# A change to a kernel

A Trainium2 kernel in raw Bass. Each change is traced through the code before it is run; then its result is given, and at the end why.

## The inputs

The reference program's inputs, by name, type and shape:

~~~text
L0_attn_x: float32 [32, 256, 128]
L0_attn_W_qkv: float32 [384, 128]
L0_attn_W_out: float32 [128, 128]
L0_ffn_wqkv: float32 [2, 128, 1536]
L0_ffn_q_scale: float32 [2, 64]
L0_ffn_k_scale: float32 [2, 64]
L0_ffn_wo: float32 [2, 512, 128]
L0_ffn_ln_g: float32 [2, 128]
L0_ffn_ln_b: float32 [2, 128]
L0_ffn_w1: float32 [2, 128, 682]
L0_ffn_b1: float32 [2, 682]
L0_ffn_w2: float32 [2, 341, 128]
L0_ffn_b2: float32 [2, 128]
~~~

## The kernel

This version passes the check below. Parts that the changes do not touch are left out, as marked.

~~~python
import numpy as np
from contextlib import ExitStack
import concourse.bass as bass
from concourse import mybir
F32 = mybir.dt.float32
F32R = mybir.dt.float32r
BF16 = mybir.dt.bfloat16
ALU = mybir.AluOpType
ACT = mybir.ActivationFunctionType
AX = mybir.AxisListType
SEQS, T, D = 32, 256, 128
TILES = T // 128
EPS = 1e-5
MASKED = -1e30
HA, DA = 16, 8
CHUNKS = HA // 4
SCALE_A = float(np.float32(1.0) / np.sqrt(np.float32(DA)))
HB, DB, WINDOW = 8, 64, 64
# ... lines 19 to 23 left out
def live(seq):
    return not isinstance(seq, int) or 0 <= seq < SEQS
def count(seq, per_seq, unit=0):
    return seq * per_seq + unit + 1
def landed(seq, parity):
    return seq * 8 + (16 - 8 * parity)
def masked_max(nc, neg_max, scores, mask):
    return nc.vector.tensor_tensor_reduce(out=scores, in0=scores, in1=mask, scale=-1.0, scalar=-MASKED, op0=ALU.add,
                                          op1=ALU.min, accum_out=neg_max)
def build(nc, t, out):
    with ExitStack() as ctx:
        def sb(name, shape, dt=F32):
            return ctx.enter_context(nc.sbuf_tensor(name, shape, dt))
        quad = ctx.enter_context(nc.psum_tensor("quad", [128, 4, 512], F32))
        banks = [quad[:, i, :] for i in range(4)]
        banks += [ctx.enter_context(nc.psum_tensor(f"bank{i}", [128, 512], F32)) for i in range(4, 8)]
        m = dict(
            xa=sb("xa", [128, SEQS * TILES, D]),
            z=sb("z", [128, SEQS * TILES, D]),
            ident=sb("ident", [128, 128]),
# ... lines 44 to 50 stand in the diff
        constants(nc, ctx, t, window, mlp)
        with nc.Fori(0, DEPTH) as layer:
            window_stage(nc, t, m, quad, banks, window, layer)
            mlp_stage(nc, t, m, banks, mlp, layer, out)
def constants(nc, ctx, t, window, mlp):
    loaded = ctx.enter_context(nc.semaphore("const_loaded"))
    names = ("rope", "head_sum", "mask_q", "mask_k", "head_row")
    with nc.Block() as block:
        @block.sync
        def _(sp):
            for name in names:
                sp.dma_start(window[name][:], t["b_" + name]).then_inc(loaded, 16)
            sp.wait_ge(loaded, 16 * len(names))
        @block.vector
        def _(dve):
            nc.vector.memset(window["hT"][64:128, 0:1], 0.0)
            dve.wait_ge(loaded, 16 * len(names))
# ... lines 68 to 74 stand in the diff
            return ctx.enter_context(nc.sbuf_tensor("a_" + name, shape, dt))
        def sem(name):
            return ctx.enter_context(nc.semaphore("a_" + name))
        w_qk = sb("w_qk", [128, 4, 128])
        w_v = sb("w_v", [128, 128])
# ... lines 80 to 86 stand in the diff
        sel = sb("sel", [128, 2, 2, CHUNKS, 128], F32R)
        ones = sb("ones", [128, 32])
        xn = sb("xn", [128, TILES, D])
# ... lines 90 to 100 left out
        qk = sb("qk", [128, 2, T])
        qk_hi = sb("qk_hi", [128, 2, T], F32R)
# ... lines 103 to 109 stand in the diff
        neg_maxT = [sb(f"neg_maxT{i}", [3 * HA, T], BF16) for i in range(2)]
        probs = sb("probs", [128, 8, 384])
# ... lines 112 to 117 stand in the diff
        x_in = [sem("x_in0"), sem("x_in1")]
        const_set = sem("const_set")
# ... lines 120 to 130 left out
        z_set = sem("z_set")
        xT_mm = sem("xT_mm")
        xT_set = sem("xT_set")
        qk_mm = sem("qk_mm")
        swap_mm = sem("swap_mm")
        v_mm = sem("v_mm")
# ... lines 137 to 144 left out
        s_mm = sem("s_mm")
        max_set = sem("max_set")
        m_step = sem("m_step")
        mT_mm = sem("mT_mm")
        mT_set = sem("mT_set")
        p_mm = sem("p_mm")
        mx_mm = sem("mx_mm")
        mx_set = sem("mx_set")
        p_exp = sem("p_exp")
# ... lines 154 to 164 left out
        LAG = 6
        def e_head(p, k):
            return (p - 1, k - LAG) if k >= LAG else (p - 2, 16 - LAG + k)
# ... lines 168 to 180 left out
        def _(sp):
            for name, dst in (("ident", ident[:]), ("identb", identb[:])):
                sp.dma_start(dst, t[name]).then_inc(const_in, 16)
            for name, dst in (("w_qk", w_qk[:]), ("w_v", w_v[:]), ("w_out", w_out[:]), ("rope_c", rope_c[:]),
                              ("rope_s", rope_s[:]), ("mask_q", mask_q[:]), ("max_rows", max_rows[:]), ("k_ones", k_ones[:]),
                              ("sel", sel_raw[:])):
                sp.dma_start(dst, t["a_" + name]).then_inc(const_in, 16)
            for s in range(2):
                sp.dma_start(xa[:, rows(s), :], x_tiles[s]).then_inc(x_in[s], 16)
            with sp.Fori(1, SEQS // 2) as i:
                for par in range(2):
                    s = i * 2 + par
                    sp.wait_ge(x_in[par], landed(s - 2, par))
                    sp.dma_start(xa[:, rows(s), :], x_tiles[bass.ds(s, 1)].rearrange("n p t d -> p (n t) d")).then_inc(x_in[par], 16)
        @block.gpsimd
        def _(pool):
            nc.gpsimd.memset(v[0][:], 0.0).then_inc(const_set, 1)
            nc.gpsimd.memset(v[1][:], 0.0).then_inc(const_set, 1)
# ... lines 199 to 205 stand in the diff
                                        base=0, channel_multiplier=-1).then_inc(p_set, 1)
            def norm_apply(s, dst, mv, rs, centred, dst_sem):
                wide = [128, TILES, D]
                pool.sem_inc(pool_held, 1)
                nc.gpsimd.tensor_tensor(dst, xa[:, rows(s), :], mv[:, :, 0:1].broadcast_to(wide), ALU.subtract).then_inc(centred, 1)
                pool.wait_ge(centred, count(s, 1))
                pool.sem_inc(pool_held, 1)
                nc.gpsimd.tensor_tensor(dst, dst, rs[:].unsqueeze(2).broadcast_to(wide), ALU.mult).then_inc(dst_sem, 1)
# ... lines 214 to 247 left out
        def _(pe):
# ... lines 249 to 251 left out
            def transpose_x(s):
# ... lines 253 to 257 left out
                for i in range(TILES):
                    last = nc.tensor.transpose(bank_7[:, i * 128:(i + 1) * 128], xn[:, i, :], ident[:])
                last.then_inc(xT_mm, 1)
            def project_qk(s, par):
# ... lines 262 to 264 left out
                for i in range(2):
                    last = nc.tensor.matmul(bank_6[:, i * T:(i + 1) * T], w_qk[:, i, :], xT[par][:], start=True, stop=True)
                last.then_inc(qk_mm, 1)
            def project_swapped(s, par):
                for i in range(2):
                    last = nc.tensor.matmul(bank_7[:, i * T:(i + 1) * T], w_qk[:, 2 + i, :], xT[par][:], start=True, stop=True)
                last.then_inc(swap_mm, 1)
            def project_v(s, par):
# ... lines 273 to 276 left out
                for i in range(TILES):
                    last = nc.tensor.matmul(bank_7[:, i * 128:(i + 1) * 128], xT[par][:, i * 128:(i + 1) * 128], w_v[:],
                                            start=True, stop=True)
                last.then_inc(v_mm, 1)
            def spread(s, c):
# ... lines 282 to 290 left out
                for i in range(2):
                    dst = bank_6[:, i * T:(i + 1) * T]
# ... lines 293 to 318 stand in the diff
                else:
                    pe.wait_ge(mx_set, count(s, 2, 0))
                for i in range(2):
                    last = nc.tensor.matmul(bank_m[:, i * T:(i + 1) * T], max_rows[:, 2 * pair + i, :], neg_maxT[par][:],
                                            start=True, stop=True)
                last.then_inc(mx_mm, 1)
            def weigh(s, c, par):
# ... lines 326 to 330 left out
                for half in range(2):
                    for kt in range(2):
                        for j in range(4):
# ... lines 334 to 337 left out
                            last = nc.tensor.matmul(dst, lhs, src, start=(kt == 0), stop=(kt == 1), skip_group_check=True)
                last.then_inc(o_mm, 1)
            def transpose_max(s):
# ... lines 341 to 346 left out
                for i in range(2):
                    last = nc.tensor.transpose(partsT[0:3 * HA, i * 128:(i + 1) * 128], parts[:, i, :], identb[:])
                last.then_inc(mT_mm, 1)
            def project_out(s, i):
# ... lines 351 to 353 left out
                elif live(s + 1):
                    pe.wait_ge(mx_set, count(s + 1, 2, 1))
                elif live(s - 1):
                    pe.wait_ge(xa_set, count(s - 1, 1))
                for c in range(CHUNKS):
                    last = nc.tensor.matmul(bank_m[:, i * 128:(i + 1) * 128], oT[:, c, i * 128:(i + 1) * 128],
                                            w_out[:, c, :], start=(c == 0), stop=(c == CHUNKS - 1))
# ... lines 361 to 371 stand in the diff
                        spread(p + 1, 0)
                    if k == 12 and live(p - 1):
# ... lines 374 to 393 left out
        def _(dve):
            dve.wait_ge(const_in, 16 * N_CONST)
            nc.vector.tensor_copy(sel[:].rearrange("p a b c n -> p (a b c n)"), sel_raw[:]).then_inc(sel_set, 1)
            def norm_stats(s, st, mv, st_sem, mv_sem, done):
# ... lines 398 to 404 left out
                for i in range(TILES):
                    dve.wait_ge(st_sem, count(s, 2, i))
# ... lines 407 to 424 stand in the diff
                nc.vector.tensor_tensor(rest2[:], rest1[:], parts[:, :, HA:2 * HA], ALU.subtract).then_inc(m_step, 1)
                dve.wait_ge(m_step, count(s, 5, 3))
                nc.vector.tensor_copy(parts[:, :, 2 * HA:3 * HA], rest2[:]).then_inc(m_step, 1)
            def set_max(s, par):
# ... lines 429 to 431 left out
                nc.vector.tensor_copy(neg_maxT[par][:], partsT[0:3 * HA, :]).then_inc(mT_set, 1)
            def add_max(s, pair, par):
                dve.wait_ge(mx_mm, count(s, 2, pair))
                q = slots[par][:, 2 * pair:2 * pair + 2, 0, :]
                nc.vector.tensor_tensor(q, q.bitcast(F32), bank_m[:].rearrange("p (a t) -> p a t", a=2), ALU.add).then_inc(mx_set, 1)
            def normalize(s, c):
# ... lines 438 to 440 left out
                nc.vector.tensor_tensor(oT[:, c, :], bank_o[:, 0:T], inv_den[:], ALU.mult).then_inc(oT_set, 1)
            def period(p, par):
                for k in range(16):
                    if k == 3 and live(p - 1):
# ... lines 445 to 451 stand in the diff
                    if k == 6 and live(p + 1):
                        dve.wait_ge(qk_mm, count(p + 1, 1))
                        if live(p):
                            dve.wait_ge(qk_set, count(p, 1))
                        nc.vector.tensor_tensor(rot_c[:], bank_6[:].rearrange("p (a t) -> p a t", a=2), rope_c[:],
                                                ALU.mult).then_inc(rot_c_set, 1)
                    if k == 7 and live(p + 1):
                        dve.wait_ge(swap_mm, count(p + 1, 1))
                        nc.vector.tensor_tensor(rot_s[:], bank_7[:].rearrange("p (a t) -> p a t", a=2), rope_s[:],
                                                ALU.mult).then_inc(rot_s_set, 1)
# ... lines 462 to 477 left out
        def _(act):
            nc.scalar.preload_act_table_set("natural_log_exp_and_others")
            act.wait_ge(const_set, 4)
            def rsqrt_var(s, mv, lv, rs, mv_sem, lv_sem, rs_sem, used):
# ... lines 482 to 485 left out
                act.wait_ge(lv_sem, count(s, 1))
                if live(s - 1):
# ... lines 488 to 497 stand in the diff
                    act.wait_ge(invd_set, count(s, 4, c - 1))
                nc.scalar.activation(log_den[:], bank_o[:, T:2 * T], ACT.Ln).then_inc(logd_set, 1)
                act.wait_ge(logd_set, count(s, 4, c))
                if c > 0 or live(s - 1):
                    act.wait_ge(oT_set, count(s, 4, c - 1))
                nc.scalar.activation(inv_den[:], log_den[:], ACT.Exp, scale=-1.0).then_inc(invd_set, 1)
# ... lines 504 to 517 stand in the diff
                    if k == 13 and live(p + 1):
                        set_slots(p + 1, 0, 1 - par)
                    if k == 14 and live(p):
                        act.wait_ge(v_mm, count(p, 1))
# ... lines 522 to 545 left out
def window_stage(nc, t, m, quad, banks, w, layer):
    z, ident, identb = m["z"], m["ident"], m["identb"]
# ... lines 548 to 550 left out
    s_ = w["sems"]
    def count(seq, per_seq, unit=0):
        return (layer * SEQS + seq) * per_seq + unit + 1
# ... lines 554 to 561 left out
    def rows(seq):
        return bass.ds(seq * TILES, TILES) if not isinstance(seq, int) else slice(seq * TILES, seq * TILES + TILES)
    UNITS = ("q heads 0-3", "k heads 0-3", "q heads 4-7", "k heads 4-7")
    with nc.Block() as block:
        @block.sync
        def _(sp):
            for name in ("w_qk", "w_v", "w_o", "scales"):
                sp.dma_start(g[name] if name in ("w_qk", "w_v") else g[name][:], t["b_" + name][bass.ds(layer, 1)].rearrange("l p n -> p (l n)")).then_inc(s_["w_in"], 16)
            def period(p, par):
                s = p + 1
                if live(s):
                    sp.wait_ge(s_["rnorm"], count(s, 1))
# ... lines 574 to 581 stand in the diff
            def add_halves(s, u):
                pool.wait_ge(s_["rot"], count(s, 8, 2 * u + 1))
                if live(s - 1):
                    pool.wait_ge(s_["normed"], count(s - 1, 4, u))
                for half in range(2):
                    nc.gpsimd.tensor_tensor(g["unit"][u][:, half, :], g["rot_c"][u % 2][:, half, :],
                                            g["rot_s"][u % 2][:, 1 - half, :], ALU.add).then_inc(s_["summed"], 1)
            def period(p, par):
                if live(p + 2):
                    if live(p + 1):
                        pool.wait_ge(s_["hT_mm"], count(p + 1, 1))
                    pool.sem_inc(s_["pool_held"], 1)
                    nc.gpsimd.tensor_copy(g["z_in"][:], z[:, rows(p + 2), :]).then_inc(s_["z_in"], 1)
# ... lines 595 to 597 left out
                if live(p + 2):
                    pool.wait_ge(s_["hT_hi"], count(p + 2, 1))
                    if live(p):
                        pool.wait_ge(s_["v_mm"], count(p, 2, 1))
                    nc.gpsimd.tensor_tensor(g["hT_lo"][par][:], g["hT"][:], g["hT_hi"][par][:].bitcast(F32),
                                            ALU.subtract).then_inc(s_["hT_lo"], 1)
# ... lines 604 to 607 left out
        def _(pe):
            pe.wait_ge(s_["w_in"], 64 * (layer + 1))
# ... lines 610 to 621 stand in the diff
            def project_qk(s, u, par):
                if u == 0:
                    pe.wait_ge(s_["hT_lo"], count(s, 1))
                if u > 0 or live(s - 1):
                    pe.wait_ge(s_["rot"], count(s, 8, 2 * u - 1))
                for half in range(2):
                    dst, c = bank_6[:, half * T:(half + 1) * T], slice((2 * u + half) * 128, (2 * u + half + 1) * 128)
                    nc.tensor.matmul(dst, g["w_qk_hi"][:, c], g["hT_hi"][par][:], start=True, stop=False)
                    nc.tensor.matmul(dst, g["w_qk_hi"][:, c], g["hT_lo"][par][:], start=False, stop=False)
                    last = nc.tensor.matmul(dst, g["w_qk_lo"][:, c], g["hT_hi"][par][:], start=False, stop=True)
                last.then_inc(s_["qk_mm"], 1)
            def project_v(s, i, par):
                if i == 0 and live(s - 2):
                    pe.wait_ge(s_["logd"], count(s - 2, 2, 1))
                elif i == 1 or live(s - 1):
                    pe.wait_ge(s_["v"], count(s, 2, i - 1))
                hi, lo = (g[part][par][:, i * 128:(i + 1) * 128] for part in ("hT_hi", "hT_lo"))
                nc.tensor.matmul(bank_7[:], hi, g["w_v_hi"][:], start=True, stop=False)
                nc.tensor.matmul(bank_7[:], hi, g["w_v_lo"][:], start=False, stop=False)
# ... lines 641 to 650 stand in the diff
                                                start=(half == 0), stop=(half == 1), skip_group_check=True)
                last.then_inc(s_["ssq_mm"], 1)
# ... lines 653 to 655 left out
            def score(s, group, par):
                pe.wait_ge(s_["normed"], count(s, 4, 2 * group + 1))
                if live(s - 2 + group):
                    pe.wait_ge(s_["p"], count(s - 2 + group, 2, 1 - group))
                elif group == 1 or live(s - 1):
                    pe.wait_ge(s_["max"], count(s - 1 + group, 4, 3 - 2 * group))
                for half in range(2):
                    q, k = strips(s, group, par, 0, half), strips(s, group, par, 1, half)
                    for j in range(4):
                        nc.tensor.matmul(quad[:, j, 0:128], q[j][:, 0:128], k[j][:, 0:128], start=(half == 0), stop=False,
                                         skip_group_check=True)
                    for j in range(4):
                        nc.tensor.matmul(quad[:, j, 128:320], q[j][:, 128:256], k[j][:, 64:256], start=False, stop=False,
                                         skip_group_check=True)
                for j in range(4):
                    last = nc.tensor.matmul(quad[:, j, 0:320], identb[:], g["mask_q"][:], start=False, stop=True,
                                            skip_group_check=True)
                last.then_inc(s_["s_mm"], 1)
            def score_t(s, group, par):
                if group == 0:
                    pe.wait_ge(s_["mT"], count(s, 1))
                if live(s + 1):
                    pe.wait_ge(s_["max"], count(s + 1, 4, 2 * group + 1))
                else:
                    pe.wait_ge(s_["p"], count(s - 1 + group, 2, 1 - group))
                for half in range(2):
                    q, k = strips(s, group, par, 0, half), strips(s, group, par, 1, half)
                    for j in range(4):
                        nc.tensor.matmul(quad[:, j, 0:192], k[j][:, 0:128], q[j][:, 0:192], start=(half == 0), stop=False,
                                         skip_group_check=True)
                    for j in range(4):
                        nc.tensor.matmul(quad[:, j, 192:320], k[j][:, 128:256], q[j][:, 128:256], start=False, stop=False,
                                         skip_group_check=True)
                r = [slice(32 * j, 32 * j + 6) for j in range(4)]
                nm = g["neg_maxT"][par]
                for j in range(4):
                    nc.tensor.matmul(quad[:, j, 0:192], g["head_row"][r[j], group, :], nm[r[j], 0:192], start=False, stop=False,
                                     skip_group_check=True)
                for j in range(4):
                    nc.tensor.matmul(quad[:, j, 192:320], g["head_row"][r[j], group, :], nm[r[j], 128:256], start=False, stop=False,
                                     skip_group_check=True)
                for j in range(4):
                    last = nc.tensor.matmul(quad[:, j, 0:320], identb[:], g["mask_k"][:], start=False, stop=True,
                                            skip_group_check=True)
                last.then_inc(s_["p_mm"], 1)
            def weigh(s, group, par):
# ... lines 702 to 705 left out
                def head_tiles(dst, lhs, first):
                    for kt in range(2):
                        for j in range(4):
                            src = g["probs"][:, 4 * group + j, 192:320] if kt else g["probs"][:, 4 * group + j, 0:192]
                            last = nc.tensor.matmul(dst[32 * j:32 * j + 32, (128 if kt else 0):(256 if kt else 192)], lhs(kt, j), src,
                                                    start=(kt == 0 and first), stop=(kt == 1), skip_group_check=True)
                    return last
# ... lines 713 to 719 left out
                head_tiles(bank_o[:, T:2 * T], v_of(1), False).then_inc(s_["o_mm"], 1)
            def transpose_max(s):
# ... lines 722 to 729 stand in the diff
                last.then_inc(s_["mT_mm"], 1)
            def project_out(s, i, par):
# ... lines 732 to 737 stand in the diff
                    pe.wait_ge(s_["mT"], count(s + 1, 1))
                elif live(s - 1):
                    pe.wait_ge(s_["z_set"], count(s - 1, 1))
                for c in range(4):
                    last = nc.tensor.matmul(bank_m[:, i * 128:(i + 1) * 128], g["oT"][par][:, c, i * 128:(i + 1) * 128],
                                            g["w_o"][:, c * D:(c + 1) * D], start=(c == 0), stop=(c == 3))
                last.then_inc(s_["out_mm"], 1)
            def period(p, par):
                if live(p):
                    score(p, 0, par)
# ... lines 748 to 753 left out
                if live(p - 1):
                    score_t(p - 1, 0, 1 - par)
                if live(p):
                    project_v(p, 0, par)
                if live(p + 1):
# ... lines 759 to 770 stand in the diff
                    project_qk(p + 2, 0, par)
                if live(p - 1):
                    score_t(p - 1, 1, 1 - par)
# ... lines 774 to 780 left out
        def _(dve):
            dve.wait_ge(s_["w_in"], 64 * (layer + 1))
# ... lines 783 to 794 left out
            def row_max(s, group, par):
                dve.wait_ge(s_["s_mm"], count(s, 2, group))
                for i, cols in enumerate((slice(0, 128), slice(128, 320))):
                    nc.vector.tensor_reduce(g["row_max"][par][:, i, 4 * group:4 * group + 4], quad[:, :, cols], AX.X, ALU.max
                                            ).then_inc(s_["max"], 1)
            def cut_max(s, par):
                mx = g["row_max"][par][:].rearrange("p i (a j) -> p i j a", j=4)
                parts = g["parts"][:].rearrange("p i (j n) -> p i j n", j=4)
# ... lines 803 to 818 left out
            def set_max(s, par):
                dve.wait_ge(s_["mT_mm"], count(s, 1))
                if live(s - 2):
                    dve.wait_ge(s_["p_mm"], count(s - 2, 2, 1))
                nc.vector.tensor_copy(g["neg_maxT"][par][:], partsT).then_inc(s_["mT"], 1)
            def rotate(s, u):
                dve.wait_ge(s_["squares"], count(s, 4, u))
                if u >= 2 or live(s - 1):
                    dve.wait_ge(s_["summed"], 2 * count(s, 4, u - 2))
                src = bank_6[:].rearrange("p (a t) -> p a t", a=2)
                nc.vector.tensor_tensor(g["rot_c"][u % 2][:], src, g["tab_c"][:, u % 2], ALU.mult).then_inc(s_["rot"], 1)
                nc.vector.tensor_tensor(g["rot_s"][u % 2][:], src, g["tab_s"][:, u % 2], ALU.mult).then_inc(s_["rot"], 1)
            def clip_squares(s):
                dve.wait_ge(s_["ssq_mm"], count(s, 1))
                if live(s - 1):
# ... lines 834 to 840 stand in the diff
                for side in range(2):
                    u = 2 * pair + side
                    nc.vector.tensor_tensor(g["heads"][par][u][:], g["unit"][u][:],
                                            g["rep"][u][:].unsqueeze(1).broadcast_to([128, 2, T]),
                                            ALU.mult).then_inc(s_["normed"], 1)
            def set_oT(s, group, par):
# ... lines 847 to 850 left out
                nc.vector.tensor_tensor(g["oT"][par][:, 2 * group:2 * group + 2, :], bank_o[:].rearrange("p (h t) -> p h t", h=2),
                                        g["inv_den"][:].unsqueeze(1).broadcast_to([128, 2, T]), ALU.mult).then_inc(s_["oT"], 1)
# ... lines 853 to 863 left out
            def period(p, par):
                if live(p + 1):
                    rotate(p + 1, 1)
                if live(p):
                    row_max(p, 0, par)
# ... lines 869 to 875 left out
                    rotate(p + 1, 2)
                if live(p - 3):
# ... lines 878 to 887 stand in the diff
                    set_oT(p - 1, 0, 1 - par)
                if live(p + 2):
# ... lines 890 to 897 left out
        def _(act):
            nc.scalar.preload_act_table_set("natural_log_exp_and_others")
            act.wait_ge(s_["w_in"], 64 * (layer + 1))
# ... lines 901 to 907 left out
            def invert_den(s, group):
# ... lines 909 to 915 left out
                nc.scalar.activation(g["inv_den"][:], g["log_den"][:], ACT.Exp, scale=-1.0).then_inc(s_["invd"], 1)
            def square(s, u):
                act.wait_ge(s_["qk_mm"], count(s, 4, u))
                if live(s - 1):
                    act.wait_ge(s_["ssq_mm"], count(s - 1, 1))
                elif u == 0:
                    act.wait_ge(s_["w_lo"], 2 * (layer + 1))
                nc.scalar.activation(g["sq"][u], bank_6[:].rearrange("p (a t) -> p a t", a=2), ACT.Square).then_inc(s_["squares"], 1)
            def invert_norms(s):
                act.wait_ge(s_["ssq"], count(s, 1))
                if live(s - 1):
                    act.wait_ge(s_["rnorm"], count(s - 1, 1))
# ... lines 928 to 934 stand in the diff
                if live(s - 1):
                    act.wait_ge(s_["hT_lo"], count(s - 1, 1))
                nc.scalar.activation(g["hT"][0:64, :], bank_m[0:64, 0:T], ACT.Copy).then_inc(s_["hT_psum"], 1)
                nc.scalar.activation(g["hT"][64:128, 1:T], bank_m[64:128, 0:T - 1], ACT.Copy).then_inc(s_["hT_psum"], 1)
            def high_hT(s, par):
                act.wait_ge(s_["hT_psum"], count(s, 2, 1))
                if live(s - 2):
                    act.wait_ge(s_["v_mm"], count(s - 2, 2, 1))
                nc.scalar.activation(g["hT_hi"][par][:], g["hT"][:], ACT.Copy).then_inc(s_["hT_hi"], 1)
            def set_v(s, i, par):
                act.wait_ge(s_["v_mm"], count(s, 2, i))
# ... lines 946 to 948 left out
            def period(p, par):
# ... lines 950 to 961 left out
                if live(p):
                    set_v(p, 1, par)
# ... lines 964 to 973 stand in the diff
                    exp_group(p - 1, 1)
            periods(act, period)
def window_buffers(nc, ctx):
    def sb(name, shape, dt=F32):
        return ctx.enter_context(nc.sbuf_tensor("b_" + name, shape, dt))
    g = {name: sb(name, shape) for name, shape in dict(
# ... lines 980 to 982 left out
        z_in=[128, TILES, D], ssq=[128, T], log_ssq=[128, T], rn=[128, T],
        probs=[128, HB, 320], log_den=[128, T], inv_den=[128, T], hT=[128, T],
    ).items()}
    for name, shape, n in (("oT", [128, 4, T], 2), ("rot_c", [128, 2, T], 2), ("rot_s", [128, 2, T], 2), ("unit", [128, 2, T], 4), ("rep", [128, T], 4),
                           ("v", [128, TILES, HB * DB], 2), ("row_max", [128, 2, HB], 2), ("rest", [128, 2, 4, 2], 2)):
# ... lines 988 to 995 left out
    for part in ("hT_hi", "hT_lo"):
        g[part] = [sb(f"{part}{i}", [128, T], F32R) for i in range(2)]
    g["mask_q"] = sb("mask_q", [128, 320], BF16)
    g["mask_k"] = sb("mask_k", [128, 320], BF16)
# ... lines 1000 to 1008 stand in the diff
    g = w
    s_ = w["sems"]
    N = SEQS * TILES
    stats, mv, rb, rb_next = m["half_stats"], g["mv"], g["rb"], g["rb_next"]
    def count(seq, per_seq, unit=0):
        return (layer * SEQS + seq) * per_seq + unit + 1
    def rows(seq):
        return bass.ds(seq * TILES, TILES) if not isinstance(seq, int) else slice(seq * TILES, seq * TILES + TILES)
    def by_tile(a):
        return a.rearrange("p (s i) -> p i s", i=TILES)
    with nc.Block() as block:
        @block.sync
        def _(sp):
# ... lines 1022 to 1038 left out
        def _(dve):
# ... lines 1040 to 1047 left out
            means, squares = (stats[:, :, :, i:6:3].rearrange("p h n e -> p n h e") for i in (1, 2))
# ... lines 1049 to 1088 left out
    with nc.Block() as block:
# ... lines 1090 to 1094 left out
                    nc.gpsimd.tensor_tensor(g["hT_lo"][1 - par][:], g["hT"][1 - par][:], g["hT_hi"][1 - par][:].bitcast(F32),
                                            ALU.subtract).then_inc(s_["hT_lo"], 1)
# ... lines 1097 to 1122 left out
        def _(pe):
            def period(p, par):
# ... lines 1125 to 1131 left out
                if live(p):
# ... lines 1133 to 1136 left out
                    for bank, chunks in ((bank_g[par], (3, 4)), (bank_2[par], (5, 2)), (bank_a[par], (0, 1))):
                        for i, c in enumerate(chunks):
# ... lines 1139 to 1141 left out
                            last = nc.tensor.matmul(dst, g["w_1_lo"][:, w_c], hi[:], start=False, stop=True)
                        last.then_inc(s_["up_mm"], 1)
                if live(p - 1):
# ... lines 1145 to 1147 left out
                    for i in range(TILES):
                        for c in range(3):
                            last = nc.tensor.matmul(bank_o[:, i * D:(i + 1) * D], g["hid"][1 - par][:, c, i * 128:(i + 1) * 128],
# ... lines 1151 to 1210 left out
def mlp_buffers(nc, ctx, window):
    def sb(name, shape, dt=F32):
        return ctx.enter_context(nc.sbuf_tensor("c_" + name, shape, dt))
# ... lines 1214 to 1225 left out
    g["sems"] = {name: ctx.enter_context(nc.semaphore("c_" + name)) for name in names}
    g["sems"]["stored"] = [g["sems"]["stored0"], g["sems"]["stored1"]]
    return g
def layouts(x):
    bf = np.dtype("bfloat16")
# ... lines 1231 to 1242 left out
    c["a_w_qk"] = np.stack([wT[:, 0:128], wT[:, 128:256], wT[:, 0:128][:, swap], wT[:, 128:256][:, swap]], 1)
# ... lines 1244 to 1246 left out
    for h in range(HA):
        wo[32 * (h % 4):32 * (h % 4) + DA, h // 4, :] = woT[DA * h:DA * h + DA, :]
    c["a_w_out"] = wo
    freqs = (1.0 / np.float32(10000.0) ** (np.arange(0, DA, 2, dtype=f) / DA)).astype(f)
    ang = np.outer(np.arange(T, dtype=f), freqs).astype(f)
    cos, sin = np.cos(ang).astype(f), np.sin(ang).astype(f)
    pair = (np.arange(128) % DA) // 2
    rc = cos.T[pair]
    rs = sin.T[pair] * np.where(np.arange(128) % 2 == 0, -1, 1).astype(f)[:, None]
# ... lines 1256 to 1262 stand in the diff
            for slot, part in enumerate(order):
                for d in range(DA):
# ... lines 1265 to 1268 left out
    cols = [side * inner + (4 * g + j) * DB + half * 32 + d
            for g in range(2) for side in range(2) for half in range(2) for j in range(4) for d in range(32)]
    c["b_w_qk"] = wqkv[:, :, cols]
# ... lines 1272 to 1274 left out
    c["b_scales"] = np.stack([np.tile(x[name][:, half * 32:half * 32 + 32], (1, 4))
# ... lines 1276 to 1327 left out
~~~

## The check

Each version is built for the chip and then run in the instruction-level simulator with its race detector on. The run must end, and the outputs must be finite and agree with the reference within bounds. A version can fail by a data race, a semaphore race, a deadlock, NaN or inf, wrong values, a read of memory that it has not written, or a refusal by the build. The simulator fills memory that was never written with NaN and refuses most reads of bytes that still belong to an earlier tile.

## Change 1, to the kernel above

~~~diff
--- before.py
+++ after.py
@@ -44,7 +44,7 @@
             identb=sb("identb", [128, 128], BF16),
             eps=sb("eps", [128, 1]),
         )
-        attention_stage(nc, t, m, banks)
+        attention_stage(nc, t, m, quad, banks)
         m["half_stats"] = sb("half_stats", [128, 2, SEQS * TILES, 6])
         window = window_buffers(nc, ctx)
         mlp = mlp_buffers(nc, ctx, window)
@@ -68,7 +68,7 @@
             nc.vector.memset(mlp["zeros"][:], 0.0)
             nc.vector.memset(window["ones"][:], 1.0)
             nc.vector.memset(window["parts"][:], 0.0)
-def attention_stage(nc, t, m, banks):
+def attention_stage(nc, t, m, quad, banks):
     xa, z, ident, identb, eps = (m[k] for k in ("xa", "z", "ident", "identb", "eps"))
     with ExitStack() as ctx:
         def sb(name, shape, dt=F32):
@@ -80,7 +80,7 @@
         w_out = sb("w_out", [128, CHUNKS, 128])
         rope_c = sb("rope_c", [128, 2, T])
         rope_s = sb("rope_s", [128, 2, T])
-        mask_q = sb("mask_q", [128, 3 * 128])
+        mask_q = sb("mask_q", [128, 2, 128], BF16)
         max_rows = sb("max_rows", [3 * HA, CHUNKS, 128], BF16)
         k_ones = sb("k_ones", [128, 1])
         sel_raw = sb("sel_raw", [128, 16 * 128])
@@ -103,7 +103,7 @@
         qk_lo = sb("qk_lo", [128, 2, T], F32R)
         slots = [sb(f"slots{i}", [128, CHUNKS, 2, T], F32R) for i in range(2)]
         v = [sb(f"v{i}", [128, TILES, HA, 32]) for i in range(2)]
-        neg_max = [sb(f"neg_max{i}", [128, 2, HA]) for i in range(2)]
+        row_maxs = [sb(f"row_max{i}", [128, 2, HA]) for i in range(2)]
         rest1 = sb("rest1", [128, 2, HA])
         rest2 = sb("rest2", [128, 2, HA])
         parts = sb("parts", [128, 2, 3 * HA], BF16)
@@ -112,6 +112,7 @@
         log_den = sb("log_den", [128, T])
         inv_den = sb("inv_den", [128, T])
         oT = sb("oT", [128, CHUNKS, T])
+        pair_s, pair_p = quad[:, 0:2, 0:384], quad[:, 2:4, 0:384]
         bank_s, bank_p, bank_o, bank_m, bank_6, bank_7 = banks[0:2], banks[2:4], banks[4], banks[5], banks[6], banks[7]
         partsT = bank_m[:, 0:T // 2].bitcast(BF16)
         const_in = sem("const_in")
@@ -199,7 +200,7 @@
             nc.gpsimd.memset(ones[:], 1.0).then_inc(const_set, 1)
             nc.gpsimd.memset(eps[:], EPS).then_inc(const_set, 1)
             def mask(s, h):
-                pool.wait_ge(p_exp, count(s, 16, h))
+                pool.wait_ge(p_exp, count(s, 8, h // 2))
                 pool.sem_inc(pool_held, 1)
                 diag = probs[:, h % 8, :].rearrange("p (a n) -> p a n", n=128)[:, 0:3:2, :]
                 nc.gpsimd.affine_select(out=diag, in_=diag, pattern=[[0, 2], [1, 128]], compare_op=ALU.is_ge, fill=0.0,
@@ -293,26 +294,59 @@
                     nc.tensor.matmul(dst, sel[:, i, 0, c, :], qk_hi[:, i, :], start=True, stop=False)
                     last = nc.tensor.matmul(dst, sel[:, i, 1, c, :], qk_lo[:, i, :], start=False, stop=True)
                 last.then_inc(sel_mm, 1)
-            def score(s, h, par):
+            def score_wait(s, h):
                 if h % 4 == 0:
                     pe.wait_ge(slots_set, 2 * count(s, 4, h // 4))
                 if h >= 2 or live(s - 1):
-                    pe.wait_ge(max_set, 2 * count(s, 16, h - 2))
-                r = slice(32 * (h % 4), 32 * (h % 4) + 32)
-                q, k, bank = slots[par][r, h // 4, 0, :], slots[par][r, h // 4, 1, :], bank_s[h % 2]
-                nc.tensor.matmul(bank[:, 0:128], q[:, 0:128], k[:, 0:128], start=True, stop=False, skip_group_check=True)
-                nc.tensor.matmul(bank[:, 128:384], q[:, 128:256], k[:, 0:256], start=False, stop=True,
-                                 skip_group_check=True).then_inc(s_mm, 1)
-            def score_t(s, h, par):
+                    pe.wait_ge(max_set, 2 * count(s, 8, h // 2 - 1))
+            def score_t_wait(s, h):
                 if h % 8 == 0:
                     pe.wait_ge(mx_set, count(s, 2, h // 8))
                 if h >= 2 or live(s - 1):
-                    pe.wait_ge(p_exp, count(s, 16, h - 2))
+                    pe.wait_ge(p_exp, count(s, 8, h // 2 - 1))
+            def head_qk(h, par):
                 r = slice(32 * (h % 4), 32 * (h % 4) + 32)
-                q, k, bank = slots[par][r, h // 4, 0, :], slots[par][r, h // 4, 1, :], bank_p[h % 2]
-                nc.tensor.matmul(bank[:, 0:256], k[:, 0:128], q[:, 0:256], start=True, stop=False, skip_group_check=True)
-                nc.tensor.matmul(bank[:, 256:384], k[:, 128:256], q[:, 128:256], start=False, stop=True,
-                                 skip_group_check=True).then_inc(p_mm, 1)
+                return slots[par][r, h // 4, 0, :], slots[par][r, h // 4, 1, :]
+            def score_first(h, par):
+                for i in range(2):
+                    q, k = head_qk(h + i, par)
+                    nc.tensor.matmul(bank_s[i][:, 0:128], q[:, 0:128], k[:, 0:128], start=True, stop=False, skip_group_check=True)
+            def score_second(h, par):
+                for i in range(2):
+                    q, k = head_qk(h + i, par)
+                    last = nc.tensor.matmul(bank_s[i][:, 128:384], q[:, 128:256], k[:, 0:256], start=False, stop=False,
+                                            skip_group_check=True)
+                return last
+            def score_t_first(h, par):
+                for i in range(2):
+                    q, k = head_qk(h + i, par)
+                    nc.tensor.matmul(bank_p[i][:, 0:256], k[:, 0:128], q[:, 0:256], start=True, stop=False, skip_group_check=True)
+            def score_t_second(h, par):
+                for i in range(2):
+                    q, k = head_qk(h + i, par)
+                    last = nc.tensor.matmul(bank_p[i][:, 256:384], k[:, 128:256], q[:, 128:256], start=False, stop=True,
+                                            skip_group_check=True)
+                last.then_inc(p_mm, 1)
+            def scores(p, k, par):
+                s, h = e_head(p, k)
+                par_t = 1 - par if k >= LAG else par
+                if live(p):
+                    score_wait(p, k)
+                    score_first(k, par)
+                if live(s):
+                    score_t_wait(s, h)
+                    score_t_first(h, par_t)
+                if live(p):
+                    score_second(k, par)
+                if live(s):
+                    score_t_second(h, par_t)
+                if live(p):
+                    mask_scores()
+            def mask_scores():
+                for i in range(2):
+                    diag = bank_s[i][:, 0:384].rearrange("p (a n) -> p a n", n=128)[:, 0:3:2, :]
+                    last = nc.tensor.matmul(diag, identb[:], mask_q[:], start=False, stop=True, skip_group_check=True)
+                last.then_inc(s_mm, 1)
             def place_max(s, pair, par):
                 if pair == 0:
                     pe.wait_ge(mT_set, count(s, 1))
@@ -361,11 +395,8 @@
                 last.then_inc(out_mm, 1)
             def period(p, par):
                 for k in range(16):
-                    if live(p):
-                        score(p, k, par)
-                    s, h = e_head(p, k)
-                    if live(s):
-                        score_t(s, h, 1 - par if k >= LAG else par)
+                    if k % 2 == 0:
+                        scores(p, k, par)
                     if k in (0, 3, 8) and live(p):
                         spread(p, 1 + (k + 1) // 4)
                     if k == 13 and live(p + 1):
@@ -407,18 +438,19 @@
                     dve.sem_inc(dve_held, 1)
                     nc.vector.bn_aggr(mv[:, i, :], st[:, i, :]).then_inc(mv_sem, 1)
             def row_max(s, h, par):
-                dve.wait_ge(s_mm, count(s, 16, h))
+                dve.wait_ge(s_mm, count(s, 8, h // 2))
                 dve.sem_inc(dve_held, 1)
                 for i, cols in enumerate((slice(0, 128), slice(128, 384))):
-                    masked_max(nc, neg_max[par][:, i, h:h + 1], bank_s[h % 2][:, cols], mask_q[:, cols]).then_inc(max_set, 1)
+                    nc.vector.tensor_reduce(row_maxs[par][:, i, h:h + 2], pair_s[:, :, cols], AX.X, ALU.max).then_inc(max_set, 1)
             def cut_max(s, par):
-                nm = neg_max[par]
-                dve.wait_ge(max_set, 2 * count(s, 16, 15))
+                mx = row_maxs[par]
+                dve.wait_ge(max_set, 2 * count(s, 8, 7))
                 if live(s - 1):
                     dve.wait_ge(mT_mm, count(s - 1, 1))
-                nc.vector.tensor_copy(parts[:, :, 0:HA], nm[:]).then_inc(m_step, 1)
+                nc.vector.tensor_scalar(parts[:, :, 0:HA], mx[:], -1.0, None, ALU.mult).then_inc(m_step, 1)
                 dve.wait_ge(m_step, count(s, 5, 0))
-                nc.vector.tensor_tensor(rest1[:], nm[:], parts[:, :, 0:HA], ALU.subtract).then_inc(m_step, 1)
+                nc.vector.scalar_tensor_tensor(out=rest1[:], in0=mx[:], scalar=-1.0, in1=parts[:, :, 0:HA], op0=ALU.mult,
+                                               op1=ALU.subtract).then_inc(m_step, 1)
                 dve.wait_ge(m_step, count(s, 5, 1))
                 nc.vector.tensor_copy(parts[:, :, HA:2 * HA], rest1[:]).then_inc(m_step, 1)
                 dve.wait_ge(m_step, count(s, 5, 2))
@@ -445,7 +477,7 @@
                         set_max(p - 1, 1 - par)
                     if k in (5, 8) and live(p - 1):
                         add_max(p - 1, k // 8, 1 - par)
-                    if live(p):
+                    if k % 2 == 0 and live(p):
                         row_max(p, k, par)
                     if k == 0 and live(p - 1):
                         cut_max(p - 1, 1 - par)
@@ -488,10 +520,10 @@
                     act.wait_ge(used, count(s - 1, 1))
                 nc.scalar.activation(rs[:], lv[:], ACT.Exp, scale=-0.5).then_inc(rs_sem, 1)
             def exp_head(s, h):
-                act.wait_ge(p_mm, count(s, 16, h))
+                act.wait_ge(p_mm, count(s, 8, h // 2))
                 if h % 4 == 0 and (h >= 8 or live(s - 1)):
                     act.wait_ge(o_mm, count(s, 4, h // 4 - 2))
-                nc.scalar.activation(probs[:, h % 8, :], bank_p[h % 2][:, 0:384], ACT.Exp, scale=SCALE_A).then_inc(p_exp, 1)
+                nc.scalar.activation(probs[:, h % 8:h % 8 + 2, :], pair_p, ACT.Exp, scale=SCALE_A).then_inc(p_exp, 1)
             def invert_den(s, c):
                 act.wait_ge(o_mm, count(s, 4, c))
                 if c > 0 or live(s - 1):
@@ -504,14 +536,14 @@
             def set_slots(s, c, par):
                 act.wait_ge(sel_mm, count(s, 4, c))
                 if live(s - 2):
-                    act.wait_ge(p_mm, count(s - 2, 16, 4 * c + 3))
+                    act.wait_ge(p_mm, count(s - 2, 8, 2 * c + 1))
                 nc.scalar.activation(slots[par][:, c, 0, :], bank_6[:, 0:T], ACT.Copy).then_inc(slots_set, 1)
                 nc.scalar.activation(slots[par][:, c, 1, :], bank_6[:, T:2 * T], ACT.Identity, bias=k_ones[:, 0:1]
                                      ).then_inc(slots_set, 1)
             def period(p, par):
                 for k in range(16):
                     s, h = e_head(p, k)
-                    if live(s):
+                    if k % 2 == 0 and live(s):
                         exp_head(s, h)
                     if k in (0, 3, 8) and live(p):
                         set_slots(p, 1 + (k + 1) // 4, par)
@@ -574,8 +606,9 @@
                     if live(s - 1):
                         sp.wait_ge(s_["normed"], count(s - 1, 4, 3))
                     for u in range(4):
-                        norms = g["rn"][32 * u:32 * u + 4, :]
-                        sp.dma_start(g["rep"][u][:], norms.unsqueeze(1).broadcast_to([4, 32, T])).then_inc(s_["rep_in"], 16)
+                        for j in range(4):
+                            sp.dma_start(g["rep"][u][32 * j:32 * j + 32, :], g["rn"][32 * u + j:32 * u + j + 1, :].broadcast_to([32, T])
+                                         ).then_inc(s_["rep_in"][u // 2], 16)
             periods(sp, period)
         @block.gpsimd
         def _(pool):
@@ -610,12 +643,8 @@
             pe.wait_ge(s_["w_lo"], 2 * (layer + 1))
             def transpose_z(s):
                 pe.wait_ge(s_["z_in"], count(s, 1))
-                if live(s - 3):
-                    pe.wait_ge(s_["mT"], count(s - 3, 1))
-                elif live(s - 2):
-                    pe.wait_ge(s_["ssq"], count(s - 2, 1))
-                elif live(s - 1):
-                    pe.wait_ge(s_["hT_psum"], count(s - 1, 2, 1))
+                if live(s - 1):
+                    pe.wait_ge(s_["ssq"], count(s - 1, 1))
                 for i in range(TILES):
                     last = nc.tensor.transpose(bank_m[:, i * 128:(i + 1) * 128], g["z_in"][:, i, :], ident[:])
                 last.then_inc(s_["hT_mm"], 1)
@@ -641,10 +670,10 @@
                 nc.tensor.matmul(bank_7[:], lo, g["w_v_hi"][:], start=False, stop=True).then_inc(s_["v_mm"], 1)
             def sum_squares(s):
                 pe.wait_ge(s_["squares"], count(s, 4, 3))
-                if live(s + 1):
-                    pe.wait_ge(s_["hT_psum"], count(s + 1, 2, 1))
+                if live(s - 2):
+                    pe.wait_ge(s_["mT"], count(s - 2, 1))
                 else:
-                    pe.wait_ge(s_["mT"], count(s - 2, 1))
+                    pe.wait_ge(s_["hT_psum"], count(s, 2, 1))
                 for half in range(2):
                     for u in range(4):
                         last = nc.tensor.matmul(bank_m[32 * u:32 * u + 32, 0:T], g["head_sum"][:], g["sq"][u][:, half, :],
@@ -722,8 +751,8 @@
                 pe.wait_ge(s_["cut"], count(s, 5, 4))
                 if live(s - 2):
                     pe.wait_ge(s_["z_set"], count(s - 2, 1))
-                elif live(s + 1):
-                    pe.wait_ge(s_["ssq"], count(s + 1, 1))
+                elif live(s + 2):
+                    pe.wait_ge(s_["hT_psum"], count(s + 2, 2, 1))
                 pe.sem_inc(s_["pe_held"], 1)
                 for i in range(2):
                     last = nc.tensor.transpose(partsT[:, i * 128:(i + 1) * 128], g["parts"][:, i, :], identb[:])
@@ -732,6 +761,8 @@
                 pe.wait_ge(s_["oT"], count(s, 2, 1))
                 if i == 1:
                     pass
+                elif live(s + 4):
+                    pe.wait_ge(s_["hT_psum"], count(s + 4, 2, 1))
                 elif live(s + 3):
                     pe.wait_ge(s_["ssq"], count(s + 3, 1))
                 elif live(s + 1):
@@ -759,12 +790,12 @@
                     project_qk(p + 1, 3, 1 - par)
                 if live(p):
                     project_v(p, 1, par)
+                if live(p + 1):
+                    sum_squares(p + 1)
                 if live(p + 2):
                     transpose_z(p + 2)
                 if live(p):
                     score(p, 1, par)
-                if live(p + 1):
-                    sum_squares(p + 1)
                 if live(p - 1):
                     weigh(p - 1, 0, 1 - par)
                 if live(p + 2):
@@ -834,7 +865,7 @@
                     dve.wait_ge(s_["log_norm"], count(s - 1, 1))
                 nc.vector.tensor_scalar(g["ssq"][:], bank_m[:, 0:T], NORM_MIN ** 2, None, ALU.max).then_inc(s_["ssq"], 1)
             def apply_norms(s, pair, par):
-                dve.wait_ge(s_["rep_in"], 64 * count(s, 1))
+                dve.wait_ge(s_["rep_in"][pair], 128 * count(s, 1))
                 dve.wait_ge(s_["summed"], 2 * count(s, 4, 2 * pair + 1))
                 if live(s - 2):
                     dve.wait_ge(s_["p_mm"], count(s - 2, 2, pair))
@@ -878,10 +909,10 @@
                     half_stats(p - 3)
                 if live(p + 1):
                     rotate(p + 1, 3)
+                if live(p + 1):
+                    clip_squares(p + 1)
                 if live(p):
                     row_max(p, 1, par)
-                if live(p + 1):
-                    clip_squares(p + 1)
                 if live(p):
                     cut_max(p, par)
                 if live(p - 1):
@@ -928,7 +959,8 @@
                 nc.scalar.activation(g["log_ssq"][:], g["ssq"][:], ACT.Ln, scale=NORM_SHIFT ** 2).then_inc(s_["log_norm"], 1)
                 act.wait_ge(s_["log_norm"], count(s, 1))
                 if live(s - 1):
-                    act.wait_ge(s_["rep_in"], 64 * count(s - 1, 1))
+                    for pair in range(2):
+                        act.wait_ge(s_["rep_in"][pair], 128 * count(s - 1, 1))
                 nc.scalar.activation(g["rn"][:], g["log_ssq"][:], ACT.Exp, scale=-0.5).then_inc(s_["rnorm"], 1)
             def set_hT(s):
                 act.wait_ge(s_["hT_mm"], count(s, 1))
@@ -964,10 +996,10 @@
                 if live(p + 2):
                     set_hT(p + 2)
                     high_hT(p + 2, par)
+                if live(p + 1):
+                    invert_norms(p + 1)
                 if live(p - 1):
                     invert_den(p - 1, 0)
-                if live(p + 1):
-                    invert_norms(p + 1)
                 if live(p + 2):
                     square(p + 2, 0)
                 if live(p - 1):
@@ -1000,9 +1032,10 @@
     g["head_row"] = sb("head_row", [128, 2, 128], BF16)
     g["parts"] = sb("parts", [128, 2, 128], BF16)
     g["neg_maxT"] = [sb(f"neg_maxT{i}", [128, T], BF16) for i in range(2)]
-    names = """w_in normed p_mm rot summed hT_mm z_in z_set ssq hT_psum hT_hi hT_lo rep_in w_hi w_lo v v_mm qk_mm squares ssq_mm mT rnorm
+    names = """w_in normed p_mm rot summed hT_mm z_in z_set ssq hT_psum hT_hi hT_lo rep_in0 rep_in1 w_hi w_lo v v_mm qk_mm squares ssq_mm mT rnorm
         max s_mm p oT den_mm o_mm cut mT_mm out_mm tables log_norm logd invd half_stats pe_held dve_held pool_held""".split()
     g["sems"] = {name: ctx.enter_context(nc.semaphore("b_" + name)) for name in names}
+    g["sems"]["rep_in"] = [g["sems"]["rep_in0"], g["sems"]["rep_in1"]]
     return g
 def mlp_stage(nc, t, m, banks, w, layer, out):
     z, xa, ident = m["z"], m["xa"], m["ident"]
@@ -1256,7 +1289,7 @@
     c["a_rope_c"] = np.stack([rc, rc], 1)
     c["a_rope_s"] = np.stack([rs, rs], 1)
     tri = np.where(np.arange(128)[None, :] > np.arange(128)[:, None], MASKED, 0.0)
-    c["a_mask_q"] = np.concatenate([tri, 0 * tri, tri], 1).astype(f)
+    c["a_mask_q"] = np.stack([tri, tri], 1).astype(bf)
     sel = np.zeros((128, 2, 2, CHUNKS, 128), f)
     for side, order in enumerate(((0, 0, 1), (0, 1, 0))):
         for h in range(HA):
~~~

### Trace

1. The hunks in order.
 - `attention_stage` receives `quad`. `mask_q` becomes bf16 [128,2,128].
 - `neg_max` becomes `row_maxs`. `pair_s` and `pair_p` view banks 0-1 and 2-3.
 - Pool `mask` waits `p_exp` per pair.
 - PE runs `scores` for two heads at even k and adds mask matmuls.
 - DVE uses `tensor_reduce`, and `cut_max` negates. ACT exponentiates two heads and `set_slots` counts pairs.
 - Window: 16 row-broadcast DMAs per sequence on `rep_in[0/1]`.
 - Window `bank_m`: the order becomes `sum_squares`, then `transpose_z`, with new waits. DVE and ACT are reordered to match.
 - Host: `a_mask_q` is stacked as bf16.

2. Does every count on the paired semaphores fit? `s_mm`, `p_mm` and `p_exp` now rise once per pair, 8 per sequence, and `max_set` rises 16 per sequence. `score_wait(s,2)` waits 2*(8s+1), the first pair's two reduces. At h=14 it is 2*(8s+7). At h=0 with s-1 live it is 16s, everything earlier. `score_t_wait` at h=10 waits 8s+5, pairs 0-4. `exp_head(s,14)` waits 8s+8. `mask(s,7)` waits 8s+4, the pair holding heads 6 and 7. `set_slots(s,3)` waits 8(s-2)+8, and c=0 waits 8(s-2)+2, heads 0-3. All agree. The waits at the head of `weigh` are left out.

3. Is the pairing sound around `LAG = 6`? k=0 gives (p-2, 10), k=4 gives (p-2, 14), k=6 gives (p-1, 0), k=14 gives (p-1, 8). Every h is even, and the tests h%8==0 and h%4==0 still fall on called heads. `par_t` is par for p-2 and 1-par for p-1. `probs` h%8 is at most 6, so the slice of two stays inside 8, and both heads share one chunk of four, so the `o_mm` wait covers both.

4. Does the interleaving disturb the PSUM bits? In bank 0: `score_first` start=True on columns 0:128 clears the bank's bits and sets those; `score_second` start=False on 128:384 finds clear bits and overwrites. The mask matmul start=False on 0:128 and 256:384 finds set bits and adds. The transposed scores go to banks 2 and 3, which are other zero regions. Row tiles: head h writes only bank 0 and head h+1 only bank 1, so tiles differing in rows do not share a bank. The next pair reaches the bank only after `max_set`. Closed.

5. Is the mask right? `identb.T @ mask_q` gives tri, -1e30 where key exceeds query. Columns 0:128 are queries 0-127 against keys 0-127; columns 256:384 are queries 128-255 against keys 128-255. These are the diagonals that `0:3:2` picks. Output and moving shapes are both [128,2,128], 256 columns. -1e30 fits bf16's range. `mask_q` and `identb` ride on `const_in`, whose DMA count is unchanged; the opening PE waits are left out, yet `w_qk` and `ident` need the same loads.

6. Does the maximum keep its sign? Formerly it was min(-score); now it is max(score) into [128,2] from [128,2,128] or [128,2,256]. `cut_max` writes -mx to bf16, then rest1 = mx*-1 - parts, the same residual. Only one tensor input comes from PSUM in the reduce, and the fp32 output goes to SBUF. The `row_maxs` readers finish before `m_step` 1, which DVE waits on before going further, so the later overwrite of that parity is ordered.

7. Does `row_max(p,k)` now deadlock, since `s_mm` follows `score_t`? At k=6 PE needs `mx_set` pair 0; DVE does `add_max` at k=5, ahead of `row_max(p,6)`. At k=14 it needs pair 1, done at k=8. `p_exp` for the preceding pair comes from ACT position k-2, whose `p_mm` came from PE position k-2. Slots for k=4, 8, 12 come from ACT positions 0, 3, 8. `set_slots(p,2)` at k=3 needs heads to 11 of p-2, which PE issues at k=0. The visible chain goes forward; the positions of `place_max` and `normalize` are left out.

8. ACT reads banks 2-3 while PE writes 0-1, and PE returns to 2-3 only after `p_exp`. DVE reads 0-1 after `s_mm`, the last mask matmul; matmuls complete in order per the Trainium skill's TensorE page. No bank conflict.

9. Do the rep DMAs carry the right rows and counts? Formerly row 32u+j filled partitions 32j..32j+31 of `rep[u]`; now one DMA does each j with the same mapping. Per sequence `rep_in[0]` gets 2*4*16 = 128, as does `rep_in[1]`. `apply_norms` waits 128*count(s,1) on its pair's semaphore. Could the next sequence's increments fill that count? SP waits `normed` count(s-1,4,3), after both pairs consumed, so no. That same wait guards rewriting `rep`. `rn` is overwritten only after both semaphores reach full count. The source steps 0 in dim 0: the DMA page of the Trainium skill lets a source repeat and takes partitions from dim 0, which suits this form, although it does not name a zero partition step.

10. Is `bank_m` ordered at the start? p=-2: hT(0). p=-1: `sum_squares(0)` waits `hT_psum` of 0, then `transpose_z(1)` waits `ssq(0)`. p=0: `sum_squares(1)` waits `hT_psum(1)`, `transpose_z(2)` waits `ssq(1)`. p=1: `transpose_max(0)` waits `hT_psum(2)`, `sum_squares(2)` waits `mT(0)`. Each wait names the last reader.

11. Middle, p=10: `sum_squares(11)` waits `mT(9)`; `transpose_z(12)` waits `ssq(11)`; `project_out(8,0)` waits `hT_psum(12)`; next, at p=11, `transpose_max(10)` waits `z_set(8)`; `sum_squares(12)` waits `mT(10)`. The ring closes. The call placing `project_out` at p-2 is left out, but its old `ssq(s+3)` wait and the `z_set(s-2)` wait imply it.

12. End: p=30: `sum_squares(31)` waits `mT(29)`, `project_out(28)` has no s+4 and takes `ssq(31)`. p=31: `transpose_max(30)` takes `z_set(28)`, `project_out(29)` takes `mT(30)`. p=32: `transpose_max(31)` takes `z_set(29)`. `project_out` of s=30 takes `mT(31)`, of s=31 `z_set(30)`. Complete.

13. Does the reorder hang? `sum_squares(p+1)` needs `squares` 3, from `project_qk(p+1,3)` just ahead, and `mT(p-1)`, which `score_t(p-1,0)` already required. `transpose_z` needs `clip_squares(p+1)`, now ahead of `row_max(p,1)` on DVE, so DVE does not wait for the later `score(p,1)`. ACT does `set_hT(p+2)`, then `invert_norms(p+1)`; `rep_in` of p comes from SP after `rnorm(p)` and `normed(p-1)`, both earlier. `invert_den` follows without feeding them. No cycle.

14. Names: `rep_in` in the sems dictionary becomes a list, and both printed users index it. Space growth is negligible, with one extra semaphore.

15. The riskiest new access is `sum_squares` overwriting `bank_m`, closed by `pe.wait_ge(s_["mT"], count(s - 2, 1))` with the ring of step 11. The step-0 partition source and the left-out callers carry the remaining doubt. No printed line yields a fault; the forecast is a pass.

Verdict before the run: it passes the check (chance of passing: 80 in 100).

### Result

The version was refused by the build.

~~~text
ValueError: Cannot broadcast partition dimension for SBTensorHandle or PSumTensorHandle
  line 598, in window_stage: @block.sync
  line 612, in _: periods(sp, period)
  line 588, in periods: period(p, p % 2)
  line 610, in period: sp.dma_start(g["rep"][u][32 * j:32 * j + 32, :], g["rn"][32 * u + j:32 * u + j + 1, :].broadcast_to([32, T])
~~~

## Trying a fix

The build refuses `broadcast_to` on the partition dimension of an SBUF tensor. Line 610, in `period` of the window's SP block, slices one row, `g["rn"][32 * u + j:32 * u + j + 1, :]`, whose shape is [1, T], and broadcasts it to [32, T]. The dimension grown from 1 to 32 is dim 0, the partitions. The change set this off: the old line took four rows, put a new free dimension behind them with `unsqueeze(1)`, and broadcast that to [4, 32, T], leaving dim 0 at 4. A repair must repeat each row 32 times without growing dim 0. The old form on one row does so, [1, 32, T], which holds the 32*T elements of the destination, and keeps the 16 row DMAs and the counts of 128. The other printed broadcasts grow free dimensions only.

~~~diff
--- before.py
+++ after.py
@@ -608,6 +608,6 @@
                     for u in range(4):
                         for j in range(4):
-                            sp.dma_start(g["rep"][u][32 * j:32 * j + 32, :], g["rn"][32 * u + j:32 * u + j + 1, :].broadcast_to([32, T])
-                                         ).then_inc(s_["rep_in"][u // 2], 16)
+                            norm = g["rn"][32 * u + j:32 * u + j + 1, :].unsqueeze(1).broadcast_to([1, 32, T])
+                            sp.dma_start(g["rep"][u][32 * j:32 * j + 32, :], norm).then_inc(s_["rep_in"][u // 2], 16)
             periods(sp, period)
         @block.gpsimd
~~~

Dim 0 stays at one partition and the repeat is a free dimension of step 0, as in the form that passed before with four rows. Each semaphore still gains 2*4*16 = 128 per sequence, which its waits name. The risks are a shape check between [32, T] and [1, 32, T], though [128, T] against [4, 32, T] was accepted, and a second fault among the many other hunks, which the build error hid. Chance of passing: 79 in 100.

The patched version passed the check.

The run confirms that the [1, 32, T] source builds, that its shape is accepted against [32, T], and that no second fault lay behind the refusal in this check; the patched version was not run on a chip. No run tested the other hunks one by one. The patch cures the fault for the check and gives up no part of the change: the row DMAs and the paired semaphores stay.

## Why change 1 failed

The rule comes from the builder's message: `broadcast_to` may not widen the first dimension of an SBUF or PSUM tensor, because that dimension is the partitions. A repeat has to sit in a later dimension. Before the change, `norms.unsqueeze(1)` supplied such a dimension ahead of the broadcast, so these lines were accepted.

On a chip. The build refuses this version, so no program exists and nothing reaches a chip.

The trace in hindsight. Step 9 went wrong. It reached the exact operand and wrote that "The source steps 0 in dim 0", then let it through because the DMA page "lets a source repeat and takes partitions from dim 0". The permission to repeat a source does not settle which dimension `broadcast_to` may widen, and that call is what the builder refused. Step 15 kept the doubt but forecast a pass, and its "No printed line yields a fault" is false: the printed DMA line is the one refused.

The printed code gave the warning: the removed line and the Pool operands `mv[:, :, 0:1].broadcast_to(wide)` and `rs[:].unsqueeze(2).broadcast_to(wide)` widen only later dimensions. The SBUF page of the Trainium skill adds that a compute operand's dim 0 must step exactly one row; that is for engines, not DMAs, so it supports suspicion only.

Step 14 miscounts, without bearing on the result: it says that "both printed users" index `rep_in`, but three printed places do, the DMA's `then_inc` in SP and the waits in `apply_norms` and `invert_norms`.

To carry over. When a change calls `broadcast_to` on an SBUF or PSUM tensor, for a DMA or for an engine, check which dimension it widens: the builder refuses to widen the partition dimension, so a repeat made with this call must sit in a later dimension, either added or already there with size 1.
